# A change to a kernel

A Trainium2 kernel in raw Bass. Each change is traced through the code before it is run; then its result is given, and at the end why.

## The inputs

The reference program's inputs, by name, type and shape:

~~~text
x: float32 [6250, 256]
src: int32 [200000]
dst: int32 [200000]
L0_gnn_W: float32 [512, 256]
L0_gnn_b: float32 [256]
L0_mix_Wqkv: float32 [256, 768]
L0_mix_Wout: float32 [256, 256]
L0_mix_gamma: float32 [256]
L0_ffn_router_w: float32 [8, 256]
L0_ffn_w1: float32 [8, 256, 256]
L0_ffn_b1: float32 [8, 256]
L0_ffn_w2: float32 [8, 256, 256]
L0_ffn_b2: float32 [8, 256]
~~~

## The kernel

This version passes the check below. Parts that the changes do not touch are left out, as marked.

~~~python
from contextlib import ExitStack
import concourse.bass as bass
from concourse import mybir
F32 = mybir.dt.float32
F16 = mybir.dt.float16
I32 = mybir.dt.int32
U32 = mybir.dt.uint32
ALU = mybir.AluOpType
ACT = mybir.ActivationFunctionType
AX = mybir.AxisListType
P = 128
NODES = 6250
EDGES = 200000
D = 256
KC = D // P
HEADS = 8
DH = D // HEADS
EXPERTS = 8
LN_EPS = 1e-5
# ... lines 20 to 25 stand in the diff
EDGES_PER_NODE = EDGES // NODES
ZONE_TILES = 16
ZONE_NODES = ZONE_TILES * P // EDGES_PER_NODE
ZONE_BACK = (P - ZONE_NODES) // 2
TILES = BLOCKS * P * EDGES_PER_NODE // P
ZONES = TILES // ZONE_TILES
SUM_COLS = NODES_PAD + P
GROUP = 7
GROUPS = BLOCKS // GROUP
RING = 32
# ... lines 36 to 46 stand in the diff
TURN_PERIODS = 8
TURNS = 5
# ... lines 49 to 55 stand in the diff
C_MASK = 512
# ... lines 57 to 69 stand in the diff
TURN_STEPS = steps(TURN_PERIODS, TURN_TILES, TURN_TILES / (TURN_PERIODS * EXPERTS))
LAST_STEPS = steps(LAST_PERIODS, LAST_TILES, 3.5)[:-1]
def zones_ended(tiles):
# ... lines 73 to 79 stand in the diff
def b2_order():
    return [("zone", z) for k in range(B2_BLOCKS) for z in zones_ended(b2_tiles(k))]
def main_order(plan, heads):
    order = []
    for m, e, tiles in plan:
        if e == 0:
            order.append(("logits", m))
        if e == 2:
            order.append(("combine", m))
            if m in heads:
# ... lines 90 to 98 stand in the diff
class Uses:
    def __init__(self, base, order):
        self.base, self.at, self.count = base, {name: n for n, name in enumerate(order)}, len(order)
    def __getitem__(self, name):
        return self.base + self.at[name]
USES_B1 = len(b1_order())
USES_B2 = len(b2_order())
# ... lines 106 to 112 stand in the diff
HEAD0 = [("q", 0), ("context", 0), ("zone", 0), ("zone", 1), ("tokens", 0), ("logits", 0)]
BASE_MAIN = BASE_HEAD0 + len(HEAD0)
BASE_LAST = BASE_MAIN + TURNS * USES_TURN
LAST_ORDER = main_order(LAST_STEPS, range(LAST_PERIODS - 1))
class Block_:
    def __init__(self, number, half, parity):
        self.n, self.half, self.par = number, half, parity
# ... lines 120 to 122 left out
def gps_kernel(nc, x, src, dst, gnn_w, gnn_b, wqkv, wout, gamma, router_wt, w1, b1t, w2, b2, consts, out):
    with ExitStack() as ctx:
        def sb(name, cols, dt=F32, rows=P):
            return ctx.enter_context(nc.sbuf_tensor("sb_" + name, [rows, cols], dt))
        def bank(name):
            return ctx.enter_context(nc.psum_tensor("ps_" + name, [P, 512], F32))
        def sem(name):
            return ctx.enter_context(nc.semaphore(name))
        table = nc.dram_tensor("xn_table", [NODES_PAD, 2 * D], F16, kind="Internal").ap()
        xnt_dram = nc.dram_tensor("xn_transposed", [BLOCKS * P, D], F32, kind="Internal").ap()
        kv_dram = nc.dram_tensor("keys_values", [NODES_PAD, 2 * D], F32, kind="Internal").ap()
        zone_sum = [bank("zone0"), bank("zone1")]
        turned = bank("turned")
# ... lines 136 to 146 stand in the diff
        w_nb = sb("w_nb", KC * D)
        w_out = sb("w_out", KC * D)
        w_mix = sb("w_mix", KC * D)
        bias_row = sb("bias_row", D)
# ... lines 151 to 163 left out
        zone_deg = sb("zone_deg", ZONES + 3)
# ... lines 165 to 167 left out
        small = sb("small", 256)
        small_i = sb("small_i", 32, I32)
# ... lines 170 to 176 left out
        w_kv3 = w_kv[:, :].rearrange("p (k c) -> p k c", k=KC)
# ... lines 178 to 183 left out
        xn_all = arena[:, :].rearrange("p (b d) -> p b d", d=D)
        WE = EXPERTS * KC * D
# ... lines 186 to 189 left out
        def halves(ap):
            return ap.rearrange("p (k c) -> p k c", k=KC)
        def by_head(ap):
            return ap.rearrange("p (h c) -> p h c", h=HEADS)
        late = 2 * WE
        xnt = [buf(arena, n, late) for n in (0, 1)]
        x_in = [buf(arena, n, late) for n in (2, 3)]
        out_sb = [buf(arena, n, late) for n in (4, 5)]
        self_part, q_soft, gathered = (buf(arena, n, late) for n in (6, 7, 8))
        g_out, g_square, mixed, partly, x_mid = (buf(arena, n, late) for n in (9, 10, 11, 12, 13))
        tokens = buf(arena, 14, late)
# ... lines 201 to 207 left out
        xn_b = buf(stage, 0)
        xnt_b = [buf(stage, 1), buf(stage, 2)]
        kv_b = [stage[:, 3 * D:5 * D], stage[:, 5 * D:7 * D]]
        k_max = buf(stage, 7)
        k_max_row = buf(stage, 8)
        k_max_wide = buf(stage, 9)
# ... lines 214 to 220 stand in the diff
        var_eps = small[:, 56:63]
        half_v = small[:, 63:70]
        rstd7 = [small[:, 216:223], small[:, 223:230]]
        shift7 = [small[:, 230:237], small[:, 237:244]]
        far_max = small[:, 84:85]
        k_col = small[:, 85:87]
# ... lines 227 to 233 stand in the diff
        sq_var = small[:, 118:120]
        inv_norms = small[:, 120:122]
        h2 = small[:, 122:124]
        st6b = small[:, 124:130]
        mvb = small[:, 130:132]
        var_b = small[:, 132:133]
        inv_b = small[:, 133:134]
        h_b = small[:, 134:135]
# ... lines 242 to 272 left out
        zone_copied = sem("zone_copied")
        zone_added = sem("zone_added")
        turn_filled, turn_read = sem("turn_filled"), sem("turn_read")
        pre_idx, pre_landed = sem("pre_idx"), sem("pre_landed")
# ... lines 277 to 283 stand in the diff
        k_chain = sem("k_chain")
        k_landed = [sem(f"k_landed{n}") for n in range(KV_BUFS)]
        k_shifted, k_exped, context_summed = sem("k_shifted"), sem("k_exped"), sem("context_summed")
# ... lines 287 to 291 left out
        sums_staged = sem("sums_staged")
# ... lines 293 to 297 left out
        hidden_act = sem("hidden_act")
        expert_filled = sem("expert_filled")
        expert_added = sem("expert_added")
# ... lines 301 to 307 stand in the diff
                sp.sem_inc(s, 16)
            x_rows = x.rearrange("(b p) d -> p b d", p=P)
            for g in range(GROUPS):
                sp.dma_start(xn_all[:, g * GROUP:(g + 1) * GROUP, :],
                             x_rows[:, g * GROUP:(g + 1) * GROUP, :]).then_inc(x_landed[g], 16)
                if g == 1:
                    sp.dma_start(far[:, :].bitcast(I32), dst).then_inc(dst_landed, 16)
            sp.dma_start(cst[:, :], consts).then_inc(const_landed, 16)
# ... lines 316 to 329 left out
            for g in range(GROUPS):
                sp.wait_ge(lo_made, g + 1)
                sp.dma_start(table_rows[:, g * GROUP:(g + 1) * GROUP, :],
                             rows16_of(g)).then_inc(rows_stored[g % 2], 16)
                if g == GROUPS // 2:
# ... lines 335 to 360 stand in the diff
                keys = kv_dram[bass.ds(b * P, rows), 0:D]
                values = kv_dram[bass.ds(b * P, rows), D:2 * D].rearrange("p (k c) -> p k c", k=KC)
                sp.dma_start(k_b[n][0:rows], keys).then_inc(k_landed[n], 16)
                sp.dma_start(v_b[n][0:rows, :, 0:P], values).then_inc(k_landed[n], 16)
            def load_block(b):
                sp.dma_start(xnt[b.par], xnt_dram[bass.ds(b.n * P, P), :]).then_inc(xnt_landed[b.par], 16)
                sp.dma_start(x_in[b.par], x[bass.ds(b.n * P, P), :]).then_inc(xin_landed[b.par], 16)
# ... lines 368 to 371 left out
            with sp.Fori(0, B2_TURNS - 1) as i:
                for k in range(B2_BLOCKS):
                    sp.wait_ge(context_summed, i * B2_BLOCKS + k + 1)
                    load_kv(i * B2_BLOCKS + k + KV_BUFS, k % KV_BUFS)
            for b in range(BLOCKS - 1 - B2_BLOCKS, BLOCKS - KV_BUFS):
                sp.wait_ge(context_summed, b + 1)
# ... lines 378 to 436 left out
        def _(pe):
# ... lines 438 to 440 left out
            def sum_tile(tile0, ring0, zone0, j):
                bank_ = zone_sum[(j // ZONE_TILES) % 2]
                oh = onehot3[:, j % OH_RING, :]
                rows = ring3[:, j % RING, :]
                first, last = j % ZONE_TILES == 0, j % ZONE_TILES == ZONE_TILES - 1
                if first:
                    pe.wait_ge(zone_copied, zone0 + j // ZONE_TILES + 1)
                pe.wait_ge(landed[j % RING], (ring0 + j // RING + 1) * 16)
                pe.wait_ge(onehot_made, tile0 + j + 1)
                pe.matmul(bank_[:, 0:D], oh, rows[:, 0:D], start=first, stop=False, skip_group_check=True)
                pe.matmul(bank_[:, 0:D + 1], oh, rows[:, D:2 * D + 1], start=False, stop=last,
                          skip_group_check=True).then_inc(tiles_used, 1)
            def turn(use, ins, width):
                pe.wait_ge(turn_read, use)
                for k in range(KC):
                    t = pe.transpose(turned[:, k * P:(k + 1) * P], ins[:, k * P:(k + 1) * P], eye)
                return t
# ... lines 458 to 464 left out
            with pe.If(some_far > 0):
                with pe.Fori(0, ZONES) as z:
                    pe.wait_ge(pre_landed, (z + 1) * (16 * ZONE_TILES))
                    stand_alone(pe, passed)
                    with pe.Fori(0, BLOCKS) as w:
                        n = z * BLOCKS + w
                        pe.wait_ge(pre_onehots, n + 1)
                        for j in range(ZONE_TILES):
# ... lines 473 to 475 left out
                            mm = pe.matmul(zone_sum[0][:, 0:D + 1], oh, rows[:, D:2 * D + 1], start=False,
                                           stop=j == ZONE_TILES - 1, skip_group_check=True)
                        mm.then_inc(pre_summed, 1)
                        pe.wait_ge(pre_copied, n + 1)
                        pe.wait_ge(pre_added, n + 1)
                        for k in range(KC):
                            t = pe.transpose(turned[:, k * P:(k + 1) * P], zone_sb[0][:, k * P:(k + 1) * P], eye)
# ... lines 483 to 506 stand in the diff
            turn(USE_KMAX_ROW, k_max_wide, D).then_inc(turn_filled, 1)
            pe.wait_ge(turn_read, USE_KMAX_ROW + 1)
            for c in range(KC):
                pe.matmul(expert[c][:, 0:P + 1], zeros[:, 0:P], zeros[:, :], start=True, stop=False,
                          skip_group_check=True)
            def add_context(b, n, rows=P, stop=False):
                pe.wait_ge(k_exped, b + 1)
                for c in range(KC):
                    mm = pe.matmul(expert[c][:, 0:P + 1], k_b[n][0:rows, c * P:(c + 1) * P],
                                   v_b[n][0:rows, c, :], start=False, stop=stop, skip_group_check=True)
# ... lines 517 to 526 stand in the diff
            def project(b):
                pe.wait_ge(xnt_landed[b.par], b.half * 16 + 16)
                if not b.first:
                    pe.wait_ge(proj_read, 2 * b.n)
                for c in range(KC):
                    mm = pe.matmul(proj[:, :], halves(xnt[b.par])[:, c, :], w_aq3[:, c, :],
                                   start=c == 0, stop=c == KC - 1)
                mm.then_inc(proj_filled, 1)
            def turn_q(b, use):
                pe.wait_ge(q_ready, b.n + 1)
                pe.wait_ge(sums_staged, b.n + 1)
# ... lines 538 to 544 stand in the diff
                pe.wait_ge(turn_read, use + 1)
                pe.wait_ge(proj_read, 2 * b.n + 1)
                for c in range(KC):
                    pe.matmul(proj[:, 0:D], halves(gathered)[:, c, :], w_nb3[:, c, :],
                              start=c == 0, stop=c == KC - 1, skip_group_check=True)
                for c in range(KC):
                    mm = pe.matmul(proj[:, D:2 * D], halves(q_turned[:, 0:D])[:, c, :], w_mix3[:, c, :],
                                   start=c == 0, stop=c == KC - 1, skip_group_check=True)
                mm.then_inc(proj_filled, 1)
            def turn_tokens(b, use):
                pe.wait_ge(tokens_ready, b.n + 1)
                turn(use, tokens, D).then_inc(turn_filled, 1)
            def route(b, use):
                pe.wait_ge(turn_read, use)
                for c in range(KC):
                    mm = pe.matmul(turned[:, 0:EXPERTS], halves(tokens_t[b.par])[:, c, :], router3[:, c, :],
                                   start=c == 0, stop=c == KC - 1, skip_group_check=True)
                mm.then_inc(turn_filled, 1)
# ... lines 563 to 570 left out
            def up(b, e):
                pe.wait_ge(hidden_act, b.n * EXPERTS + e + 1)
                for j in range(KC):
                    for c in range(KC):
                        mm = pe.matmul(hidden[e % 2][:, j * P:(j + 1) * P],
# ... lines 576 to 578 left out
            def down(n, e):
                pe.wait_ge(hidden_act, n + 3)
                pe.wait_ge(expert_added, n + 1)
                for c in range(KC):
                    mm = pe.matmul(expert[e % 2][:, 0:D], halves(act_h[e % 2])[:, c, :], w2_sb[:, e, c, :],
                                   start=c == 0, stop=c == KC - 1, skip_group_check=True)
                mm.then_inc(expert_filled, 1)
            def step(b, nxt, m, e, tiles, uses, tile0, ring0, zone0):
                for j in tiles:
                    sum_tile(tile0, ring0, zone0, j)
                if e == 0:
                    pe.wait_ge(turn_read, uses["logits", m])
# ... lines 591 to 597 left out
                up(b, e)
                if nxt:
                    if e == 0:
# ... lines 601 to 612 stand in the diff
                for j in HEAD0_PARTS[n]:
                    sum_tile(HEAD0_TILE, HEAD0_TILE // RING, HEAD0_TILE // ZONE_TILES, j)
            project(b0)
# ... lines 616 to 619 left out
            turn(uses0["context", 0], ctx_sb, D).then_inc(turn_filled, 1)
            sum_part(1)
            pe.wait_ge(turn_read, uses0["context", 0] + 1)
            pe.wait_ge(proj_read, 1)
            for c in range(KC):
                mm = pe.matmul(proj[:, c * D:(c + 1) * D], halves(ctx_t)[:, c, :], w_out3[:, c, :],
                               start=True, stop=True, skip_group_check=True)
            mm.then_inc(mix_filled, 1)
# ... lines 628 to 635 left out
            with pe.Fori(0, TURNS) as s:
                uses = Uses(s * USES_TURN + BASE_MAIN, main_order(TURN_STEPS, range(TURN_PERIODS + 1)))
                for m, e, tiles in TURN_STEPS:
                    b, nxt = (block_at(s * TURN_PERIODS, s * (TURN_PERIODS // 2), n) for n in (m, m + 1))
# ... lines 640 to 642 left out
            first, tile0 = TURNS * TURN_PERIODS, TILES - LAST_TILES
            for m, e, tiles in LAST_STEPS:
                b, nxt = (block_at(first, first // 2, n) for n in (m, m + 1))
                step(b, nxt if nxt.n < BLOCKS else None, m, e, tiles, Uses(BASE_LAST, LAST_ORDER), tile0,
                     tile0 // RING, tile0 // ZONE_TILES)
            down(BLOCKS * EXPERTS - 1, EXPERTS - 1)
        @block.scalar
# ... lines 650 to 655 stand in the diff
                    xb = xn_all[:, g * GROUP + b, :]
                    ins = act.activation(xb, xb, ACT.Identity, bias=shift7[g % 2][:, b:b + 1],
                                         scale=rstd7[g % 2][:, b:b + 1])
                ins.then_inc(xn_made, 1)
# ... lines 660 to 662 left out
                act.activation(rows16_of(g)[:, :, 0:D], xn_all[:, g * GROUP:(g + 1) * GROUP, :],
                               ACT.Copy).then_inc(hi_made, 1)
            act.wait_ge(flag_made, 1)
            some_far = act.value_load(flag[0:1, 0:1], min_val=0, max_val=P * NODES_PAD)
            with act.If(some_far > 0):
                with act.Fori(0, ZONES * BLOCKS) as n:
                    act.wait_ge(pre_summed, n + 2)
                    act.wait_ge(pre_added, n + 1)
                    act.activation(zone_sb[0][:, :], zone_sum[0][:, 0:D + 1], ACT.Copy).then_inc(pre_copied, 1)
                act.wait_ge(pre_added, ZONES * BLOCKS + 1)
            def copy_zone(tile0, zone0, z):
                act.wait_ge(tiles_used, tile0 + (z + 1) * ZONE_TILES + RING)
                act.wait_ge(zone_added, zone0 + z + 1)
                act.activation(zone_sb[z % 2][:, :], zone_sum[z % 2][:, 0:D + 1],
# ... lines 677 to 697 stand in the diff
            with act.Fori(0, B2_TURNS) as i:
# ... lines 699 to 705 stand in the diff
                act.activation(q_soft, q_soft, ACT.Exp).then_inc(q_exped, 1)
            def copy_q(b, use):
                act.wait_ge(turn_filled, use + 1)
                act.activation(q_turned, turned[:, 0:D + 1], ACT.Copy).then_inc(turn_read, 1)
            def copy_tokens(b, use):
                act.wait_ge(turn_filled, use + 1)
                act.activation(tokens_t[b.par], turned[:, 0:D], ACT.Copy).then_inc(turn_read, 1)
            def gelu(b, e):
                act.wait_ge(hidden_filled, b.n * EXPERTS + e + 1)
                act.wait_ge(expert_filled, b.n * EXPERTS + e + 1)
                for j in range(KC):
                    ins = act.activation(halves(act_h[e % 2])[:, j, :], hidden[e % 2][:, j * P:(j + 1) * P],
                                         ACT.Gelu, bias=b1_col[:, e * KC + j:e * KC + j + 1])
                ins.then_inc(hidden_act, 1)
# ... lines 720 to 744 left out
            with act.Fori(0, TURNS) as s:
                uses = Uses(s * USES_TURN + BASE_MAIN, main_order(TURN_STEPS, range(TURN_PERIODS + 1)))
                for m, e, tiles in TURN_STEPS:
                    b, nxt = (block_at(s * TURN_PERIODS, s * (TURN_PERIODS // 2), n) for n in (m, m + 1))
                    step(b, nxt, m, e, tiles, uses, s * TURN_TILES + MAIN_TILE,
                         s * (TURN_TILES // ZONE_TILES) + MAIN_TILE // ZONE_TILES)
            first, tile0 = TURNS * TURN_PERIODS, TILES - LAST_TILES
            for m, e, tiles in LAST_STEPS:
                b, nxt = (block_at(first, first // 2, n) for n in (m, m + 1))
# ... lines 754 to 756 left out
        def _(dve):
            dve.sem_inc(zone_added, 2)
            dve.sem_inc(expert_added, 2)
            dve.sem_inc(pre_added, 1)
            class Chain:
                def __init__(self, done, before, links=0):
                    self.done, self.before, self.links = done, before, links
                def link(self, ins, meanwhile=None):
                    self.links += 1
                    ins.then_inc(self.done, 1)
                    if meanwhile:
                        next(meanwhile, None)
                    dve.wait_ge(self.done, self.before + self.links)
            def rsqrt(chain, v, y, h, bits, meanwhile=None):
                chain.link(dve.tensor_scalar(bits, v.bitcast(I32), 1, None, ALU.logical_shift_right), meanwhile)
                chain.link(dve.tensor_scalar(y.bitcast(I32), bits, -1.0, float(RSQRT_MAGIC), ALU.mult, ALU.add),
                           meanwhile)
                for _ in range(3):
                    chain.link(dve.tensor_tensor(h, v, y, ALU.mult), meanwhile)
                    chain.link(dve.scalar_tensor_tensor(out=h, in0=h, scalar=-0.5, in1=y, op0=ALU.mult,
# ... lines 777 to 782 stand in the diff
            dve.memset(far_deg[:, :], 0.0)
            def take_stats(g):
                dve.wait_ge(x_landed[g], 16)
                for b in range(GROUP):
                    ins = dve.bn_stats(stats[g % 2][:, 6 * b:6 * b + 6], xn_all[:, g * GROUP + b, :])
                    if b == GROUP - 1:
                        ins.then_inc(stats_made, 1)
                    yield
            below, outside = (ring[:, :].bitcast(F32)[:, n * TILES:(n + 1) * TILES] for n in (0, 1))
            def place_edges():
# ... lines 793 to 795 left out
                dve.tensor_tensor(rel[:, :], dst_i, rel[:, :].bitcast(I32), ALU.subtract).then_inc(far_chain, 1)
# ... lines 797 to 820 left out
            for g in range(GROUPS):
# ... lines 822 to 827 left out
                for b in range(GROUP):
                    ins = dve.bn_aggr(mean_var[:, b, :], stats[g % 2][:, 6 * b:6 * b + 6])
# ... lines 830 to 832 left out
                dve.scalar_tensor_tensor(out=shift7[g % 2], in0=mean_var[:, :, 0], scalar=-1.0, in1=rstd7[g % 2],
                                         op0=ALU.mult, op1=ALU.mult).then_inc(rstd_made, 1)
                for _ in meanwhile:
                    pass
# ... lines 837 to 842 stand in the diff
            dve.wait_ge(turn_filled, USE_FLAG + 1)
            dve.tensor_copy(small[0:1, 244:245], turned[0:1, 0:1]).then_inc(turn_read, 1)
            dve.wait_ge(turn_read, USE_FLAG + 1)
            dve.tensor_copy(flag[0:1, 0:1], small[0:1, 244:245]).then_inc(flag_made, 1)
# ... lines 847 to 852 left out
            with dve.If(some_far > 0):
                with dve.Fori(0, ZONES) as z:
                    dve.tensor_scalar(far_now[:, :], far[:, bass.ds(z * ZONE_TILES, ZONE_TILES)], -1.0, None,
                                      ALU.add).then_inc(pre_chain, 1)
                    with dve.Fori(0, BLOCKS) as w:
# ... lines 858 to 860 left out
                        for j in range(ZONE_TILES):
                            ins = make_onehot(j, far_now[:, j:j + 1])
# ... lines 863 to 872 left out
                    dve.wait_ge(pre_chain, z * (BLOCKS + 1) + BLOCKS + 1)
# ... lines 874 to 876 left out
            def add_zone(uses, zone0, z, zone_expr):
                dve.wait_ge(turn_filled, uses["zone", z] + 1)
                dve.wait_ge(zone_added, zone0 + z + 2)
                window = sums3[:, :, bass.ds(zone_expr * ZONE_NODES, P)]
                dve.tensor_tensor(window, turned3, window, ALU.add).then_inc(turn_read, 1)
                dve.tensor_copy(zone_deg[:, bass.ds(zone_expr + 1, 1)],
                                zone_sb[z % 2][:, D:D + 1]).then_inc(zone_added, 1)
            def copy_rel(tile0, tiles, copies):
                dve.wait_ge(onehot_made, tile0 + LEAD)
                dve.tensor_copy(rel_now[:, 0:tiles], rel[:, bass.ds(tile0 + LEAD, tiles)]).then_inc(rel_copied, 1)
                dve.wait_ge(rel_copied, copies)
            for t in range(LEAD):
                tile_onehot(t, rel[:, t:t + 1], t)
# ... lines 890 to 906 stand in the diff
                ins = dve.memset(v_b[n][:, :, P:P + 1], 1.0)
            chain.link(ins)
            dve.wait_ge(turn_filled, USE_KMAX_COL + 1)
            dve.tensor_reduce(k_col, turned3, AX.X, ALU.max).then_inc(turn_read, 1)
            dve.wait_ge(turn_read, USE_KMAX_COL + 1)
# ... lines 912 to 914 left out
            dve.wait_ge(turn_filled, USE_KMAX_ROW + 1)
            dve.tensor_copy(k_max_row, turned[:, 0:D]).then_inc(turn_read, 1)
            dve.wait_ge(turn_read, USE_KMAX_ROW + 1)
            def shift_keys(b, uses_before, n, rows=P):
                dve.wait_ge(k_landed[n], uses_before * 32 + 32)
                dve.tensor_tensor(k_b[n][0:rows], k_b[n][0:rows], k_max_row[0:rows],
# ... lines 921 to 928 stand in the diff
                        tile_onehot(tile0 + j + LEAD, rel_now[:, j:j + 1], (j + LEAD) % OH_RING)
                    for z in zones_ended(b2_tiles(k)):
                        add_zone(uses, zone0, z, zone0 + z)
# ... lines 932 to 942 left out
            def soften_q(b):
# ... lines 944 to 947 left out
                dve.tensor_tensor(by_head(q_soft), by_head(q_soft),
                                  q_sum.unsqueeze(2).to_broadcast([P, HEADS, DH]), ALU.mult).then_inc(q_ready, 1)
            def stage_sums(b):
                dve.wait_ge(zone_added, ZONES + 2 if isinstance(b.n, int) and b.n == BLOCKS - 1 else b.n * 2 + 5)
# ... lines 952 to 958 stand in the diff
                chain.link(dve.tensor_tensor(inv_deg, q_turned[:, D:D + 1], far_deg[:, bass.ds(b.n, 1)], ALU.add),
                           meanwhile)
                chain.link(dve.tensor_scalar(inv_deg, inv_deg, 1.0, None, ALU.max), meanwhile)
                chain.link(dve.reciprocal(inv_deg, inv_deg), meanwhile)
                return chain
            def take_parts(b, chain, meanwhile=None):
# ... lines 965 to 970 left out
                dve.scalar_tensor_tensor(out=mixed, in0=proj[:, D:2 * D], scalar=mv[:, 0:1], in1=gamma_row[:, :],
                                         op0=ALU.subtract, op1=ALU.mult).then_inc(proj_read, 1)
                chain.link(dve.tensor_scalar(g_out, g_out, 0.0, None, ALU.max), meanwhile)
                chain.link(dve.tensor_tensor_reduce(g_square, g_out, g_out, 1.0, 0.0, ALU.mult, ALU.add,
# ... lines 975 to 983 stand in the diff
                chain.link(dve.scalar_tensor_tensor(out=x_mid, in0=mixed, scalar=inv_norms[:, 1:2], in1=partly,
                                                    op0=ALU.mult, op1=ALU.add), meanwhile)
            def make_tokens(b, chain, meanwhile=None):
                chain.link(dve.bn_stats(st6b, x_mid), meanwhile)
# ... lines 988 to 998 stand in the diff
                dve.wait_ge(turn_filled, use + 1)
                dve.tensor_copy(logits, turned[:, 0:EXPERTS]).then_inc(turn_read, 1)
                dve.wait_ge(turn_read, use + 1)
# ... lines 1002 to 1040 left out
            def step(b, nxt, m, e, tiles, uses, tile0, zone0, heads):
# ... lines 1042 to 1048 left out
                if nxt:
# ... lines 1050 to 1054 left out
                    if e == 3:
                        heads[m] = invert_degrees(nxt, uses["q", m + 1], meanwhile)
                        take_parts(nxt, heads[m], meanwhile)
                    if e == 4:
# ... lines 1059 to 1064 stand in the diff
                    add_expert(b.n * EXPERTS + e - 1, (e - 1) % EXPERTS, b.par if e > 0 else 1 - b.par)
                for z in zones_ended(tiles):
                    add_zone(uses, zone0, z, zone0 + z)
# ... lines 1068 to 1074 stand in the diff
                pass
            soften_q(b0)
            stage_sums(b0)
            meanwhile = onehots(HEAD0_PARTS[1], tile0)
            chain = k_links
            dve.wait_ge(context_summed, BLOCKS)
            for c in range(KC):
                ins = dve.reciprocal(ctx_scale[:, c:c + 1], expert[c][:, P:P + 1])
            chain.link(ins, meanwhile)
            chain.link(dve.tensor_scalar(ctx_scale, ctx_scale, SCALE, None, ALU.mult), meanwhile)
            for c in range(KC):
                ins = dve.scalar_tensor_tensor(out=halves(ctx_sb)[:, c, :], in0=expert[c][:, 0:P],
# ... lines 1087 to 1089 left out
            dve.wait_ge(turn_filled, uses0["context", 0] + 1)
            dve.tensor_copy(ctx_t, turned[:, 0:D]).then_inc(turn_read, 1)
# ... lines 1092 to 1094 left out
            dve.tensor_copy(w_mix[:, :], proj[:, :]).then_inc(mix_ready, 1)
# ... lines 1096 to 1098 left out
            chain = invert_degrees(b0, uses0["q", 0], meanwhile)
            take_parts(b0, chain, meanwhile)
            join_parts(b0, chain, meanwhile)
            for _ in meanwhile:
# ... lines 1103 to 1120 stand in the diff
                     tile0 // ZONE_TILES, heads)
            add_expert(BLOCKS * EXPERTS - 1, EXPERTS - 1, (BLOCKS - 1) % 2)
def constants():
    import numpy as np
# ... lines 1125 to 1163 left out
~~~

## The check

Each version is built for the chip and then run in the instruction-level simulator with its race detector on. The run must end, and the outputs must be finite and agree with the reference within bounds. A version can fail by a data race, a semaphore race, a deadlock, NaN or inf, wrong values, a read of memory that it has not written, or a refusal by the build. The simulator fills memory that was never written with NaN and refuses most reads of bytes that still belong to an earlier tile.

## Change 1, to the kernel above

~~~diff
--- before.py
+++ after.py
@@ -20,6 +20,7 @@
 NORM_FLOOR = 1e-12
 SCALE = DH ** -0.5
 RSQRT_MAGIC = 0x5F3759DF
+RSQRT_UNSCALE = -1.0 / 8192
 BLOCKS = -(-NODES // P)
 LAST_ROWS = NODES - (BLOCKS - 1) * P
 NODES_PAD = BLOCKS * P
@@ -36,11 +37,12 @@
 OH_RING = 16
 GATHERS_PER_WAIT = 8
 LEAD = 8
+B1_BLOCKS, B1_TURNS = 12, 4
 B1_TILES = 2 * ZONE_TILES
-B2_BLOCKS, B2_TURNS = 24, 2
+B2_BLOCKS, B2_TURNS = 16, 3
 B2_TILES = 2 * ZONE_TILES
-KV_BUFS = 6
-HEAD0_TILE = GROUPS * B1_TILES + B2_TURNS * B2_TILES
+KV_BUFS = 4
+HEAD0_TILE = B1_TURNS * B1_TILES + B2_TURNS * B2_TILES
 HEAD0_PARTS = (range(0, 8), range(8, 16), range(16, 2 * ZONE_TILES))
 MAIN_TILE = HEAD0_TILE + 2 * ZONE_TILES
 TURN_TILES = 14 * ZONE_TILES
@@ -49,7 +51,8 @@
 LAST_PERIODS = BLOCKS - TURNS * TURN_PERIODS
 LAST_TILES = TILES - MAIN_TILE - TURNS * TURN_TILES
 IDX_CHUNK = TURN_TILES // 4
-assert BLOCKS == GROUP * GROUPS == B2_BLOCKS * B2_TURNS + 1 and B2_BLOCKS % KV_BUFS == 0
+assert BLOCKS == GROUP * GROUPS == B1_BLOCKS * B1_TURNS + 1 == B2_BLOCKS * B2_TURNS + 1
+assert B1_BLOCKS % 2 == 0 and B2_BLOCKS % KV_BUFS == 0
 assert TILES % TURN_TILES == 0 and MAIN_TILE % RING == 0
 C_EYE = P
 C_IOTA = 384
@@ -57,13 +60,14 @@
 C_COLS = 640
 WEIGHT_LOADS = 10
 Q_LINKS, SPLIT_LINKS = 3, 1
-HEAD_LINKS = 37
+HEAD_LINKS = 32
 ROUTE_LINKS, PICK_LINKS = 9, 7
 def b1_tiles(k):
-    return range(k * B1_TILES // GROUP, (k + 1) * B1_TILES // GROUP)
+    return range(k * B1_TILES // B1_BLOCKS, (k + 1) * B1_TILES // B1_BLOCKS)
 def b2_tiles(k):
-    extra = B2_TILES - B2_BLOCKS
-    return range(extra + k if k else 0, extra + k + 1)
+    extra = 8
+    count = [0] + [extra + (B2_TILES - extra) * n // B2_BLOCKS for n in range(1, B2_BLOCKS + 1)]
+    return range(count[k], count[k + 1])
 def steps(periods, tiles, rate):
     count = [min(tiles, int(rate * k)) for k in range(periods * EXPERTS)] + [tiles]
     return [(*divmod(k + 1, EXPERTS), range(count[k], count[k + 1])) for k in range(periods * EXPERTS)]
@@ -73,7 +77,7 @@
     return [j // ZONE_TILES for j in tiles if j % ZONE_TILES == ZONE_TILES - 1]
 def b1_order():
     order = []
-    for k in range(GROUP):
+    for k in range(B1_BLOCKS):
         order.append(("xn", k))
         order += [("zone", z) for z in zones_ended(b1_tiles(k))]
     return order
@@ -90,9 +94,9 @@
                 order.append(("q", m + 1))
         if e == 3:
             order.append(("bias", m))
+        order += [("zone", z) for z in zones_ended(tiles)]
         if e == EXPERTS - 1 and m in heads:
             order.append(("tokens", m + 1))
-        order += [("zone", z) for z in zones_ended(tiles)]
     return order
 def stand_alone(engine, passed):
     engine.sem_inc(passed, 1)
@@ -106,7 +110,7 @@
 USES_TURN = len(main_order(TURN_STEPS, range(TURN_PERIODS)))
 USE_FLAG = 0
 BASE_B1 = 1
-USE_KMAX_COL = BASE_B1 + GROUPS * USES_B1
+USE_KMAX_COL = BASE_B1 + B1_TURNS * USES_B1 + 1
 USE_KMAX_ROW = USE_KMAX_COL + 1
 BASE_B2 = USE_KMAX_COL + 2
 BASE_HEAD0 = BASE_B2 + B2_TURNS * USES_B2
@@ -136,11 +140,14 @@
         proj = bank("proj")
         hidden = [bank("hidden0"), bank("hidden1")]
         expert = [bank("expert0"), bank("expert1")]
+        kv_bank = [proj, hidden[0]]
         cst = sb("consts", C_COLS)
         eye = cst[:, C_EYE:C_EYE + P]
         head_mask = cst[:, C_MASK:C_MASK + P]
         iota_e = cst[:, C_IOTA:C_IOTA + EXPERTS]
         iota16 = sb("iota16", P, F16)
+        shifted16 = sb("shifted16", 3 * P, F16)
+        deg4 = sb("deg4", 4, F16)
         ones = sb("ones", P)
         w_kv = sb("w_kv", KC * 2 * D)
         w_aq = sb("w_aq", KC * 2 * D)
@@ -214,7 +221,7 @@
         ctx_sb = buf(stage, 10)
         ctx_t = buf(stage, 11)
         k_b = [buf(arena, n, late) for n in range(4, 4 + KV_BUFS)]
-        v_first = late + (4 + KV_BUFS) * D
+        v_first = late + (5 + KV_BUFS) * D
         v_b = [arena[:, v_first + n * (D + KC):v_first + (n + 1) * (D + KC)].rearrange("p (k c) -> p k c", k=KC)
                for n in range(KV_BUFS)]
         mean_var = small[:, 42:56].rearrange("p (b c) -> p b c", c=2)
@@ -227,7 +234,6 @@
         ctx_scale = small[:, 87:89]
         q_max = small[:, 89:97]
         q_sum = small[:, 97:105]
-        deg4 = small[:, 105:109]
         inv_deg = small[:, 109:110]
         st6 = small[:, 110:116]
         mv = small[:, 116:118]
@@ -277,7 +283,8 @@
         pre_chain, pre_onehots, pre_summed = sem("pre_chain"), sem("pre_onehots"), sem("pre_summed")
         pre_copied, pre_turned, pre_added = sem("pre_copied"), sem("pre_turned"), sem("pre_added")
         xn_copied = sem("xn_copied")
-        kv_filled, kv_copied = sem("kv_filled"), sem("kv_copied")
+        kv_filled = sem("kv_filled")
+        kv_copied = sem("kv_copied")
         xnt_stored = [sem("xnt_stored0"), sem("xnt_stored1")]
         kv_stored = [sem("kv_stored0"), sem("kv_stored1")]
         k_maxed = sem("k_maxed")
@@ -301,7 +308,7 @@
         out_stored = [sem("out_stored0"), sem("out_stored1")]
         block = ctx.enter_context(nc.Block())
         def kv_uses(i, k):
-            return (4 * i if k % 2 == 0 else 3 * i) + k // 2
+            return i * (B1_BLOCKS // 2) + k // 2
         @block.sync
         def _(sp):
             for s in out_stored + kv_stored + xnt_stored:
@@ -335,26 +342,26 @@
                     sp.dma_start(idx[:, :], src).then_inc(idx_landed, 16)
                     for to, of in loads:
                         sp.dma_start(to, of).then_inc(weights_landed, 16)
+            def store_block(b, k, use):
+                sp.wait_ge(turn_read, use + 1)
+                sp.dma_start(xnt_dram[bass.ds(b * P, P), :], xnt_b[k % 2]).then_inc(xnt_stored[k % 2], 16)
+                sp.wait_ge(kv_copied, b + 3)
+                sp.dma_start(kv_dram[bass.ds(b * P, P), :], kv_b[k % 2]).then_inc(kv_stored[k % 2], 16)
             def store_turn(i):
                 uses = Uses(i * USES_B1 + BASE_B1, b1_order())
-                for k in range(GROUP):
-                    sp.wait_ge(turn_read, uses["xn", k] + 1)
-                    sp.dma_start(xnt_dram[bass.ds((i * GROUP + k) * P, P), :],
-                                 xnt_b[k % 2]).then_inc(xnt_stored[k % 2], 16)
-                    sp.wait_ge(kv_copied, i * GROUP + k + 1)
-                    sp.dma_start(kv_dram[bass.ds((i * GROUP + k) * P, P), :],
-                                 kv_b[k % 2]).then_inc(kv_stored[k % 2], 16)
-            turns_w1, turns_w2 = (-(-n * EXPERTS * KC // GROUP) for n in (1, 2))
+                for k in range(B1_BLOCKS):
+                    store_block(i * B1_BLOCKS + k, k, uses["xn", k])
+            turns_w1, turns_w2 = (-(-n * EXPERTS * KC // B1_BLOCKS) for n in (1, 2))
             with sp.Fori(0, turns_w1) as i:
                 store_turn(i)
             sp.dma_start(w1_sb, w1.rearrange("e (k p) h -> p e k h", p=P)).then_inc(experts_landed, 16)
             with sp.Fori(turns_w1, turns_w2) as i:
                 store_turn(i)
             sp.dma_start(w2_sb, w2.rearrange("e (k p) h -> p e k h", p=P)).then_inc(experts_landed, 16)
-            with sp.Fori(turns_w2, GROUPS) as i:
+            with sp.Fori(turns_w2, B1_TURNS) as i:
                 store_turn(i)
-            sp.wait_ge(turn_read, BASE_B1 + GROUPS * USES_B1)
-            for n, uses_n in ((0, 4 * GROUPS), (1, 3 * GROUPS)):
+            store_block(BLOCKS - 1, 0, BASE_B1 + B1_TURNS * USES_B1)
+            for n, uses_n in ((0, BLOCKS // 2 + 1), (1, BLOCKS // 2)):
                 sp.wait_ge(kv_stored[n], 16 + 16 * uses_n)
                 sp.wait_ge(xnt_stored[n], 16 + 16 * uses_n)
             def load_kv(b, n, rows=P):
@@ -483,24 +490,27 @@
                         t.then_inc(pre_turned, 1)
                 pe.wait_ge(pre_added, ZONES * BLOCKS + 1)
             pe.wait_ge(weights_landed, 16 * WEIGHT_LOADS)
-            with pe.Fori(0, GROUPS) as i:
+            def transpose_xn(b, use):
+                pe.wait_ge(xn_copied, b + 1)
+                turn(use, xn_b, D).then_inc(turn_filled, 1)
+            def keys_values(b, k, use):
+                pe.wait_ge(turn_read, use + 1)
+                pe.wait_ge(kv_copied, b + 1)
+                for c in range(KC):
+                    mm = pe.matmul(kv_bank[k % 2][:, :], halves(xnt_b[k % 2])[:, c, :], w_kv3[:, c, :],
+                                   start=c == 0, stop=c == KC - 1)
+                mm.then_inc(kv_filled, 1)
+            with pe.Fori(0, B1_TURNS) as i:
                 uses = Uses(i * USES_B1 + BASE_B1, b1_order())
-                for k in range(GROUP):
-                    pe.wait_ge(xn_copied, i * GROUP + k + 1)
-                    turn(uses["xn", k], xn_b, D).then_inc(turn_filled, 1)
+                for k in range(B1_BLOCKS):
+                    transpose_xn(i * B1_BLOCKS + k, uses["xn", k])
                     for j in b1_tiles(k):
                         sum_tile(i * B1_TILES, i, i * 2, j)
-                    pe.wait_ge(turn_read, uses["xn", k] + 1)
-                    if k > 0:
-                        pe.wait_ge(kv_copied, i * GROUP + k)
-                    for c in range(KC):
-                        mm = pe.matmul(proj[:, :], halves(xnt_b[k % 2])[:, c, :], w_kv3[:, c, :],
-                                       start=c == 0, stop=c == KC - 1)
-                    mm.then_inc(kv_filled, 1)
+                    keys_values(i * B1_BLOCKS + k, k, uses["xn", k])
                     for z in zones_ended(b1_tiles(k)):
                         turn_zone(uses, i * 2, z)
-                    if k == GROUP - 1:
-                        pe.wait_ge(kv_copied, i * GROUP + k + 1)
+            transpose_xn(BLOCKS - 1, BASE_B1 + B1_TURNS * USES_B1)
+            keys_values(BLOCKS - 1, 0, BASE_B1 + B1_TURNS * USES_B1)
             pe.wait_ge(k_maxed, BLOCKS + 1)
             turn(USE_KMAX_COL, k_max, D).then_inc(turn_filled, 1)
             pe.wait_ge(k_chain, 3)
@@ -517,10 +527,10 @@
                 mm.then_inc(context_summed, 1)
             with pe.Fori(0, B2_TURNS) as i:
                 uses = Uses(i * USES_B2 + BASE_B2, b2_order())
-                tile0, zone0 = i * B2_TILES + GROUPS * B1_TILES, i * 2 + 2 * GROUPS
+                tile0, zone0 = i * B2_TILES + B1_TURNS * B1_TILES, i * 2 + 2 * B1_TURNS
                 for k in range(B2_BLOCKS):
                     for j in b2_tiles(k):
-                        sum_tile(tile0, i + GROUPS, zone0, j)
+                        sum_tile(tile0, i + B1_TURNS, zone0, j)
                     add_context(i * B2_BLOCKS + k, k % KV_BUFS)
                     for z in zones_ended(b2_tiles(k)):
                         turn_zone(uses, zone0, z)
@@ -538,7 +548,7 @@
                 turn(use, q_soft, D)
                 for n in range(4):
                     move = (n - 1) * ZONE_NODES - ZONE_BACK
-                    mm = pe.matmul(turned[:, D:D + 1], cst[:, P - move:2 * P - move], deg4[:, n:n + 1],
+                    mm = pe.matmul(turned[:, D:D + 1], shifted16[:, P - move:2 * P - move], deg4[:, n:n + 1],
                                    start=n == 0, stop=n == 3, skip_group_check=True)
                 mm.then_inc(turn_filled, 1)
             def mix(b, use):
@@ -601,12 +611,12 @@
                         project(nxt)
                     if e == 2:
                         turn_q(nxt, uses["q", m + 1])
-                    if e == EXPERTS - 1:
-                        turn_tokens(nxt, uses["tokens", m + 1])
                 if e > 0 or not b.first:
                     down(b.n * EXPERTS + e - 1, (e - 1) % EXPERTS)
                 for z in zones_ended(tiles):
                     turn_zone(uses, zone0, z)
+                if e == EXPERTS - 1 and nxt:
+                    turn_tokens(nxt, uses["tokens", m + 1])
             b0, b1 = Block_(0, 0, 0), Block_(1, 0, 1)
             uses0 = Uses(BASE_HEAD0, HEAD0)
             def sum_part(n):
@@ -650,6 +660,7 @@
         def _(act):
             act.sem_inc(zone_copied, 2)
             act.sem_inc(hidden_act, 2)
+            act.sem_inc(kv_copied, 2)
             for g in range(GROUPS):
                 act.wait_ge(rstd_made, g + 1)
                 for b in range(GROUP):
@@ -677,21 +688,31 @@
                                ACT.Copy).then_inc(zone_copied, 1)
             for n in (0, 1):
                 act.wait_ge(rows_stored[n], 16 * ((GROUPS + 1 - n) // 2))
-            with act.Fori(0, GROUPS) as i:
+            def copy_xn(b, before):
+                act.wait_ge(turn_filled, before)
+                act.activation(xn_b, xn_all[:, bass.ds(b, 1), :].rearrange("p b d -> p (b d)"),
+                               ACT.Copy).then_inc(xn_copied, 1)
+            def copy_xnt(i, k, use):
+                act.wait_ge(turn_filled, use + 1)
+                act.wait_ge(xnt_stored[k % 2], kv_uses(i, k) * 16 + 16)
+                act.activation(xnt_b[k % 2], turned[:, 0:D], ACT.Copy).then_inc(turn_read, 1)
+            def copy_kv(i, k):
+                b = i * B1_BLOCKS + k
+                act.wait_ge(kv_filled, b + 1)
+                act.wait_ge(kv_stored[k % 2], kv_uses(i, k) * 16 + 16)
+                act.wait_ge(k_maxed, b + 1)
+                act.activation(kv_b[k % 2], kv_bank[k % 2][:, :], ACT.Copy).then_inc(kv_copied, 1)
+            with act.Fori(0, B1_TURNS) as i:
                 uses = Uses(i * USES_B1 + BASE_B1, b1_order())
-                for k in range(GROUP):
-                    act.wait_ge(turn_filled, uses["xn", k - 1] + 1 if k else i * USES_B1 + BASE_B1)
-                    act.activation(xn_b, xn_all[:, bass.ds(i * GROUP + k, 1), :].rearrange("p b d -> p (b d)"),
-                                   ACT.Copy).then_inc(xn_copied, 1)
-                    act.wait_ge(turn_filled, uses["xn", k] + 1)
-                    act.wait_ge(xnt_stored[k % 2], kv_uses(i, k) * 16 + 16)
-                    act.activation(xnt_b[k % 2], turned[:, 0:D], ACT.Copy).then_inc(turn_read, 1)
+                for k in range(B1_BLOCKS):
+                    copy_xn(i * B1_BLOCKS + k, uses["xn", k - 1] + 1 if k else i * USES_B1 + BASE_B1)
+                    copy_xnt(i, k, uses["xn", k])
                     for z in zones_ended(b1_tiles(k)):
                         copy_zone(i * B1_TILES, i * 2, z)
-                    act.wait_ge(kv_filled, i * GROUP + k + 1)
-                    act.wait_ge(kv_stored[k % 2], kv_uses(i, k) * 16 + 16)
-                    act.wait_ge(k_maxed, i * GROUP + k + 1)
-                    act.activation(kv_b[k % 2], proj[:, :], ACT.Copy).then_inc(kv_copied, 1)
+                    copy_kv(i, k)
+            copy_xn(BLOCKS - 1, BASE_B1 + B1_TURNS * USES_B1)
+            copy_xnt(B1_TURNS, 0, BASE_B1 + B1_TURNS * USES_B1)
+            copy_kv(B1_TURNS, 0)
             def exp_keys(b, n, rows=P):
                 act.wait_ge(k_shifted, b + 1)
                 act.activation(k_b[n][0:rows], k_b[n][0:rows], ACT.Exp).then_inc(k_exped, 1)
@@ -699,7 +720,7 @@
                 for k in range(B2_BLOCKS):
                     exp_keys(i * B2_BLOCKS + k, k % KV_BUFS)
                     for z in zones_ended(b2_tiles(k)):
-                        copy_zone(i * B2_TILES + GROUPS * B1_TILES, i * 2 + 2 * GROUPS, z)
+                        copy_zone(i * B2_TILES + B1_TURNS * B1_TILES, i * 2 + 2 * B1_TURNS, z)
             exp_keys(BLOCKS - 1, 0, LAST_ROWS)
             def exp_q(b):
                 act.wait_ge(proj_read, 2 * b.n + 1)
@@ -777,6 +798,20 @@
                                                         op1=ALU.mult), meanwhile)
                     chain.link(dve.scalar_tensor_tensor(out=y, in0=h, scalar=1.5, in1=y, op0=ALU.add,
                                                         op1=ALU.mult), meanwhile)
+            def rsqrt_scaled(chain, v, z, h, bits, meanwhile=None):
+                chain.link(dve.tensor_scalar(bits, v.bitcast(I32), 1, None, ALU.logical_shift_right), meanwhile)
+                chain.link(dve.tensor_scalar(z.bitcast(I32), bits, -1.0, float(RSQRT_MAGIC), ALU.mult, ALU.add),
+                           meanwhile)
+                cols = [slice(n, n + 1) for n in range(v.shape[1])]
+                for three in (3.0, 3.0 * 2 ** 2, 3.0 * 16 ** 2):
+                    for n in cols:
+                        ins = dve.scalar_tensor_tensor(out=h[:, n], in0=z[:, n], scalar=v[:, n], in1=z[:, n],
+                                                       op0=ALU.mult, op1=ALU.mult)
+                    chain.link(ins, meanwhile)
+                    for n in cols:
+                        ins = dve.scalar_tensor_tensor(out=z[:, n], in0=h[:, n], scalar=-three, in1=z[:, n],
+                                                       op0=ALU.add, op1=ALU.mult)
+                    chain.link(ins, meanwhile)
             dve.memset(ones[:, :], 1.0)
             dve.memset(zeros[:, :], 0.0)
             dve.memset(zone_deg[:, :], 0.0)
@@ -837,6 +872,7 @@
             for _ in edges:
                 pass
             dve.wait_ge(const_landed, 16)
+            dve.tensor_copy(shifted16[:, :], cst[:, 0:3 * P])
             dve.tensor_copy(iota16[:, :], cst[:, C_IOTA:C_IOTA + P]).then_inc(far_chain, 1)
             dve.wait_ge(far_reduced, 1)
             dve.memset(ring3[:, :, 2 * D:2 * D + 1], 1.0).then_inc(cleared, 1)
@@ -890,17 +926,20 @@
             for n in (0, 1):
                 dve.wait_ge(rows_stored[n], 16 * ((GROUPS + 1 - n) // 2))
             dve.memset(k_max, -3.0e38).then_inc(k_maxed, 1)
-            with dve.Fori(0, GROUPS) as i:
+            def max_keys(b, k):
+                dve.wait_ge(kv_copied, b + 3)
+                dve.wait_ge(k_maxed, b + 1)
+                dve.tensor_tensor(k_max, k_max, kv_b[k % 2][:, 0:D], ALU.max).then_inc(k_maxed, 1)
+            with dve.Fori(0, B1_TURNS) as i:
                 uses = Uses(i * USES_B1 + BASE_B1, b1_order())
                 copy_rel(i * B1_TILES, B1_TILES, i + 1)
-                for k in range(GROUP):
+                for k in range(B1_BLOCKS):
                     for j in b1_tiles(k):
                         tile_onehot(i * B1_TILES + j + LEAD, rel_now[:, j:j + 1], (j + LEAD) % OH_RING)
-                    dve.wait_ge(kv_copied, i * GROUP + k + 1)
-                    dve.wait_ge(k_maxed, i * GROUP + k + 1)
-                    dve.tensor_tensor(k_max, k_max, kv_b[k % 2][:, 0:D], ALU.max).then_inc(k_maxed, 1)
+                    max_keys(i * B1_BLOCKS + k, k)
                     for z in zones_ended(b1_tiles(k)):
                         add_zone(uses, i * 2, z, i * 2 + z)
+            max_keys(BLOCKS - 1, 0)
             chain = Chain(k_chain, 0)
             dve.wait_ge(xn_copied, BLOCKS)
             for n in range(KV_BUFS):
@@ -921,8 +960,8 @@
                                   ALU.subtract).then_inc(k_shifted, 1)
             with dve.Fori(0, B2_TURNS) as i:
                 uses = Uses(i * USES_B2 + BASE_B2, b2_order())
-                tile0, zone0 = i * B2_TILES + GROUPS * B1_TILES, i * 2 + 2 * GROUPS
-                copy_rel(tile0, B2_TILES, i + GROUPS + 1)
+                tile0, zone0 = i * B2_TILES + B1_TURNS * B1_TILES, i * 2 + 2 * B1_TURNS
+                copy_rel(tile0, B2_TILES, i + B1_TURNS + 1)
                 for k in range(B2_BLOCKS):
                     shift_keys(i * B2_BLOCKS + k, i * (B2_BLOCKS // KV_BUFS) + k // KV_BUFS, k % KV_BUFS)
                     for j in b2_tiles(k):
@@ -952,7 +991,7 @@
                 if not b.first:
                     dve.wait_ge(proj_filled, b.n * 2)
                 dve.tensor_copy(halves(gathered), sums3[:, :, bass.ds(b.n * P + ZONE_BACK, P)])
-                dve.tensor_copy(deg4, zone_deg[:, bass.ds(b.n * 2, 4)]).then_inc(sums_staged, 1)
+                dve.tensor_copy(deg4[:, :], zone_deg[:, bass.ds(b.n * 2, 4)]).then_inc(sums_staged, 1)
             def invert_degrees(b, use, meanwhile=None):
                 chain = Chain(head_chain, b.n * HEAD_LINKS)
                 dve.wait_ge(turn_read, use + 1)
@@ -975,9 +1014,10 @@
                                                     sq_var[:, 0:1]), meanwhile)
                 chain.link(dve.tensor_scalar(sq_var[:, 1:2], mv[:, 1:2], LN_EPS, None, ALU.add), meanwhile)
             def join_parts(b, chain, meanwhile=None):
-                rsqrt(chain, sq_var, inv_norms, h2, small_i[:, 24:26], meanwhile)
-                chain.link(dve.tensor_scalar(inv_norms[:, 0:1], inv_norms[:, 0:1], 1.0 / NORM_FLOOR, None, ALU.min),
-                           meanwhile)
+                rsqrt_scaled(chain, sq_var, inv_norms, h2, small_i[:, 24:26], meanwhile)
+                dve.tensor_scalar(inv_norms[:, 1:2], inv_norms[:, 1:2], RSQRT_UNSCALE, None, ALU.mult)
+                chain.link(dve.tensor_scalar(inv_norms[:, 0:1], inv_norms[:, 0:1], RSQRT_UNSCALE, 1.0 / NORM_FLOOR,
+                                             ALU.mult, ALU.min), meanwhile)
                 dve.wait_ge(xin_landed[b.par], b.half * 16 + 16)
                 chain.link(dve.scalar_tensor_tensor(out=partly, in0=g_out, scalar=inv_norms[:, 0:1],
                                                     in1=x_in[b.par], op0=ALU.mult, op1=ALU.add), meanwhile)
@@ -988,11 +1028,13 @@
                 stand_alone(dve, passed)
                 chain.link(dve.bn_aggr(mvb, st6b), meanwhile)
                 chain.link(dve.tensor_scalar(var_b, mvb[:, 1:2], LN_EPS, None, ALU.add), meanwhile)
-                rsqrt(chain, var_b, inv_b, h_b, small_i[:, 26:27], meanwhile)
+                rsqrt_scaled(chain, var_b, inv_b, h_b, small_i[:, 26:27], meanwhile)
+                chain.link(dve.tensor_scalar(inv_b, inv_b, RSQRT_UNSCALE, None, ALU.mult), meanwhile)
                 dve.tensor_scalar(tokens, x_mid, mvb[:, 0:1], inv_b, ALU.subtract, ALU.mult).then_inc(tokens_ready, 1)
+            def start_output(b, chain):
                 dve.wait_ge(tokens_ready, b.n + 1)
                 dve.wait_ge(out_stored[b.par], b.half * 16 + 16)
-                chain.link(dve.tensor_tensor(out_sb[b.par], x_mid, tokens, ALU.add), meanwhile)
+                chain.link(dve.tensor_tensor(out_sb[b.par], x_mid, tokens, ALU.add))
                 assert chain.links == HEAD_LINKS
             def pick(b, use, meanwhile):
                 chain = Chain(route_chain, b.n * ROUTE_LINKS)
@@ -1059,6 +1101,8 @@
                         join_parts(nxt, heads[m], meanwhile)
                     if e == 5:
                         make_tokens(nxt, heads[m], meanwhile)
+                    if e == 6:
+                        start_output(nxt, heads[m])
                 for _ in meanwhile:
                     pass
                 if e > 0 or not b.first:
@@ -1068,7 +1112,7 @@
             b0, b1 = Block_(0, 0, 0), Block_(1, 0, 1)
             uses0 = Uses(BASE_HEAD0, HEAD0)
             tile0, zone0 = HEAD0_TILE, HEAD0_TILE // ZONE_TILES
-            copy_rel(tile0, MAIN_TILE - HEAD0_TILE, GROUPS + B2_TURNS + 1)
+            copy_rel(tile0, MAIN_TILE - HEAD0_TILE, B1_TURNS + B2_TURNS + 1)
             split_projection(b0)
             meanwhile = onehots(HEAD0_PARTS[0], tile0)
             for _ in meanwhile:
@@ -1103,18 +1147,19 @@
                 pass
             add_zone(uses0, zone0, 1, zone0 + 1)
             make_tokens(b0, chain)
+            start_output(b0, chain)
             heads = {}
             step(b0, b1, 0, 0, range(0), uses0, 0, 0, heads)
             with dve.Fori(0, TURNS) as s:
                 uses = Uses(s * USES_TURN + BASE_MAIN, main_order(TURN_STEPS, range(TURN_PERIODS + 1)))
                 tile0 = s * TURN_TILES + MAIN_TILE
                 zone0 = s * (TURN_TILES // ZONE_TILES) + MAIN_TILE // ZONE_TILES
-                copy_rel(tile0, TURN_TILES, s + GROUPS + B2_TURNS + 2)
+                copy_rel(tile0, TURN_TILES, s + B1_TURNS + B2_TURNS + 2)
                 for m, e, tiles in TURN_STEPS:
                     b, nxt = (block_at(s * TURN_PERIODS, s * (TURN_PERIODS // 2), n) for n in (m, m + 1))
                     step(b, nxt, m, e, tiles, uses, tile0, zone0, heads)
             first, tile0 = TURNS * TURN_PERIODS, TILES - LAST_TILES
-            copy_rel(tile0, LAST_TILES - LEAD, GROUPS + B2_TURNS + TURNS + 2)
+            copy_rel(tile0, LAST_TILES - LEAD, B1_TURNS + B2_TURNS + TURNS + 2)
             for m, e, tiles in LAST_STEPS:
                 b, nxt = (block_at(first, first // 2, n) for n in (m, m + 1))
                 step(b, nxt if nxt.n < BLOCKS else None, m, e, tiles, Uses(BASE_LAST, LAST_ORDER), tile0,
~~~

### Trace

1. Hunks in order.
- Constants: `RSQRT_UNSCALE`, B1 as 4 turns of 12 blocks plus a tail, B2 as 3 turns of 16, `KV_BUFS` 4, `HEAD_LINKS` 32, new `b1_tiles`/`b2_tiles`.
- `main_order`: zone before tokens. `USE_KMAX_COL` gains one use.
- Buffers: `kv_bank = [proj, hidden[0]]`, F16 `shifted16` and `deg4`, `v_first` moved.
- `kv_uses`, `store_block`, weight-load turns, final store counts.
- PE: `transpose_xn`, `keys_values`, B2 bases, F16 degree matmul, `turn_tokens` moved.
- ACT: `kv_copied` seeded by 2, `copy_xn`, `copy_xnt`, `copy_kv`.
- DVE: `rsqrt_scaled`, `shifted16` copy, `max_keys`, `join_parts`, `make_tokens`/`start_output` split, `copy_rel` counts.

2. Tile totals. BLOCKS is 49 = 12·4+1 = 16·3+1. TILES is 1568, `HEAD0_TILE` = 128+96 = 224, `MAIN_TILE` = 288 (divisible by 32), five turns of 224 end at 1408, and LAST_TILES = 160. `b1_tiles` gives 0..1, 2..4 and so on; tile 15 falls in k=5 and tile 31 in k=11. `b2_tiles` counts are 0, 9, 11, ..., 30, 32; tile 15 falls in k=5 and tile 31 in k=15. Every tile appears once.

3. `rel_copied` values: B1 1..4, B2 5..7, head 4+3+1 = 8, turns 9..13, last 14. Each copy adds one, so the sequence has no gap. Ring bases: B2 `i + B1_TURNS` counts 32-tile turns; the head starts at 224//32 = 7. Both match.

4. Do zones arrive before `stage_sums` needs `b.n*2+5`? The semaphore starts at 2, so block n needs 2n+3 zones. After the head 18 exist. Block 33 needs 69, and 74 exist at turn 4. Block 40 needs 83; at period 7 of turn 4 the tile count is about 196, so 12 zones give 86. In the last part block 46 needs 95 and has 88+8 = 96; block 47 needs 97 and has 98. No shortage.

5. Bank reuse. Does `pe.wait_ge(kv_copied, b + 1)` protect `kv_bank[k % 2]`? With the seed of 2, value b+1 means copies 0..b-2 are done. For b=0 and b=1 the seed suffices; b=2 needs copy 0, the last reader of `proj`; b=48 has k=0 and needs copy 46, same parity. The ACT copy of one bank and the matmul into the other are in different banks, as the Trainium skill's PSUM page demands of accesses at the same time.

6. `kv_b` and `xnt_b`. Store and `max_keys` wait for b+3 = 2+(b+1), the copy of b itself. `copy_kv` waits `k_maxed` b+1, so the max of b-1 is finished, and `kv_uses(i,k)*16+16`: i=0,k=2 asks 32, seed plus one store; the tail `kv_uses(4,0)` = 24 asks 400, seed plus 24 even stores. Final waits use 25 even and 24 odd stores, totalling 49. The `xnt_b` overwrite at b follows `turn_filled` of transpose b, queued behind `keys_values(b-1)`; matmuls complete in program order by the Trainium skill's tensor engine page.

7. The removed end-of-turn `kv_copied` wait: is a later use of `proj` or `hidden[0]` exposed? `pe.wait_ge(k_maxed, BLOCKS + 1)` needs max 48, which needs copy 48. That covers both banks.

8. Turn numbers. `b1_order` has 14 uses, so the tail is use 57 and `USE_KMAX_COL` 58. The tail `copy_xn` waits `turn_filled` 57, covering uses 0..56, then PE fills 57 and ACT reads it. Consistent.

9. Weight loads over `xn_all`. w1 covers 16 blocks and goes after 2 turns (24 blocks); w2 reaches block 32 after 3 turns (36 blocks). Each stored block has already been copied. Safe.

10. Arena. k_b holds slots 4..7; v_b runs from 9D to 9D+1032 columns, into slot 13 by 8 columns. Slots 6 and 7 are `self_part` and `q_soft`, now used by blocks 46 and 47. Their head writes consume `project(b0)`, queued on PE behind the `add_context` of blocks 46 and 47. `split_projection`'s own lines are left out; the PE order is what the printed part supports. The refill ranges are 0..31 in the loop and 32..44 after, loading 4..48. This agrees with four buffers.

11. F16 operands. `shifted16` is copied after `const_landed`, before the iota copy, long before `sums_staged`. Slices begin at 224, 160, 96, 32 and end by 352 of 384. `deg4` converts small counts exactly. Both matmul operands are F16 and accumulate in fp32 PSUM. The growth is under 1 KiB per partition.

12. Scaling. z0=y0. First trip: z1 = (vy0²-3)y0 = -2y1. Second: h=4vy1², z2=(h-12)z1 = 16y2. Third: h=256vy2², z3=(h-768)·16y2 = -8192y3. `RSQRT_UNSCALE` inverts this. For v=0, z3 is near -3·12·768·1.3e19 = -3.6e23, finite, and the min then caps at 1e12. The two column instructions are independent; the second carries the increment waited for before the next stage, and the VectorE queue is FIFO.

13. Links. The old printed rsqrt has 2+9 = 11 links, so two give 22 and the rest 15. The new one has 8, two give 16, plus 15 and one unscale link: 32. The assertion holds.

14. `start_output` at e=6 runs for `nxt` after `make_tokens` at e=5; `x_mid` and `tokens` are not rewritten until the next period. The other parity's last expert was added at e=0, and `out_stored` guards the store. No overwrite.

15. Does zone-before-tokens deadlock? Tile 79 ends a zone at m=2, e=7. PE now turns the zone, which needs `zone_copied`, before the tokens turn. If ACT waited for the tokens turn before `copy_zone`, both would stop. ACT's step body is left out and unchanged, and either ACT order would have suited the old PE order. `main_order` and PE agree; DVE's `add_zone` needs no tokens turn. This stays a residual risk, not a finding.

16. Weighing: the riskiest printed access is the alternating projection bank, closed by `pe.wait_ge(kv_copied, b + 1)` with the seed of 2. The unseen ACT order is the main doubt. All printed counts agree, so the forecast is a pass.

Verdict before the run: it passes the check (chance of passing: 80 in 100).

### Result

The version deadlocked.

~~~text
DeadlockException: Deadlock detected!
simulate(): machine quiescent with 6 timeline(s) still parked — deadlock:
  Core 0: DVE waits for an instruction of its own.
  The program has branches, so an instruction said to be still to come may never run.
  Core 0: DVE is stuck at I-14832 (EventSemaphore, just before kernel.py:993): zone_added (Sem164) is 96 and must be >= 97. DVE I-14858 (TensorCopy, kernel.py:918) would add 1, but comes 16 instructions after this wait, on the same engine; 3 more instructions would add to it.
  Core 0: PE is stuck at I-6769 (EventSemaphore, just before kernel.py:463): sums_staged (Sem202) is 46 and must be >= 47. DVE I-14834 (TensorCopy, kernel.py:994) would add 1, but comes 2 instructions after I-14832, where DVE is stuck; 2 more instructions would add to it.
  Core 0: PL is stuck at I-1891 (EventSemaphore, just before kernel.py:419): tiles_used (Sem160) is 1555 and must be >= 1560. PE I-6787 (Matmult, kernel.py:458) would add 1, but comes 15 instructions after I-6769, where PE is stuck; 44 more instructions would add to it.
  Core 0: SP is stuck at I-997 (DMACopy, kernel.py:393): expert_added (Sem212) is 362 and must be >= 370. DVE I-14843 (TensorScalarPtr, kernel.py:1070) would add 1, but comes 7 instructions after I-14832, where DVE is stuck; 31 more instructions would add to it.
  Core 0: ACT is stuck at I-8797 (Activation, kernel.py:730): turn_filled (Sem165) is 376 and must be >= 377. PE I-6775 (Matmult, kernel.py:551) would add 1, but comes 6 instructions after I-6769, where PE is stuck; 19 more instructions would add to it.
~~~

## Trying a fix

DVE waits in `stage_sums` for block 46: 46 * 2 + 5 = 97, against 96. The change makes `HEAD0_TILE` 224, so `MAIN_TILE` is 256, not step 2's 288; `LAST_TILES` is 192, and 86 zones plus the seed of 2 give 88 before `LAST_STEPS`. The expert count of 362 puts DVE in m=5, before expert 0 is added, thus likely e=1. By then 3.5 * 40 = 140 tiles have ended 8 zones; the ninth ends at tile 143, in e=2, after the wait. PE, PL, SP and ACT follow. Block 47 would fail likewise, with 168 tiles against 176. A period needs 32 tiles and gets 28. A rate of 4 supplies them; its zones end only at e=0 and e=4, places that `TURN_STEPS` already uses, whereas 3.75 would add e=1.

~~~diff
--- before.py
+++ after.py
@@ -73,5 +73,5 @@
     return [(*divmod(k + 1, EXPERTS), range(count[k], count[k + 1])) for k in range(periods * EXPERTS)]
 TURN_STEPS = steps(TURN_PERIODS, TURN_TILES, TURN_TILES / (TURN_PERIODS * EXPERTS))
-LAST_STEPS = steps(LAST_PERIODS, LAST_TILES, 3.5)[:-1]
+LAST_STEPS = steps(LAST_PERIODS, LAST_TILES, 4)[:-1]
 def zones_ended(tiles):
     return [j // ZONE_TILES for j in tiles if j % ZONE_TILES == ZONE_TILES - 1]
~~~

Before e=1 of period m, 32m tiles are done, against 32m - 16 needed up to block 47; block 48 needs all 192, reached at m=6, e=0. PE, ACT and DVE take the step plan and the use numbers from the same list. No step exceeds the four tiles already seen in the turns. The left-out gather code and the final blocks, which the first run never reached, remain the risk, and it is small. Chance of passing: 88 in 100.

The patched version passed the check.

The pass confirms that a rate of 4 keeps the zones ahead of `stage_sums`; it cures the fault in the simulator, and was not run on a chip. The e=1 placing rests partly on left-out DVE lines, which the cause marks as likely. Given up is some spreading: the last tile moves from (6,7) to (6,0), so later steps have no edge sums beside the experts. More tiles in an earlier phase could serve instead, untested.

## Why change 1 failed

The deciding rule comes from the code: an in-order engine cannot pass a wait whose count needs a zone issued behind it. PE's printed `step` shows the same cycle: `turn_q(nxt, ...)` at `e == 2` waits on `sums_staged` and stands before `turn_zone`. Before the change a larger `MAIN_TILE` protected the rate of 3.5: 90 zones, not 86, preceded the last part. A chip would hang too; the Trainium skill's hang page lists unsatisfiable semaphore waits as a cause.

The trace in hindsight. Step 2 went wrong: "`MAIN_TILE` = 288 (divisible by 32), five turns of 224 end at 1408, and LAST_TILES = 160". The printed `MAIN_TILE = HEAD0_TILE + 2 * ZONE_TILES` gives 224+32 = 256, then 1376 and 192.

Step 4 carried the two surplus zones: "block 46 needs 95 and has 88+8 = 96". The base is 86, so it has 94. For block 47 the count is 96, not 98, against 97. "After the head 18 exist" should be 16, and its 74 and 86 for turn 4 should be 72 and 84; block 40's 83 is still met.

"No shortage" and step 16's "All printed counts agree" are therefore false. Step 15's zone/tokens order is not where the run stopped, and the patched version passes with that order unchanged.

To carry over. When a change shifts work from early phases into a last part with a fixed rate, recompute the starting tile from the constants. Then compare, block by block, the zones finished before each `stage_sums` with its threshold.
